# A change to a kernel

A Trainium2 kernel in raw Bass. Each change is traced through the code before it is run; then its result is given, and at the end why.

## The inputs

From the reference program:

~~~python
kernel_name = 'mk_decoder_preln_d1_seqx_r4_2af991'
~~~

The reference program's inputs, by name, type and shape:

~~~text
x: float32 [4, 512, 512]
ctx_2048: float32 [4, 64, 512]
L0_attn_Wq: float32 [2048, 512]
L0_attn_Wk: float32 [2048, 512]
L0_attn_Wv: float32 [2048, 512]
L0_attn_Wa: float32 [16, 512]
L0_attn_Wb: float32 [16, 512]
L0_attn_Wg: float32 [2048, 512]
L0_attn_Wo: float32 [512, 2048]
L0_attn_cw_q: float32 [2048, 4]
L0_attn_cb_q: float32 [2048]
L0_attn_cw_k: float32 [2048, 4]
L0_attn_cb_k: float32 [2048]
L0_attn_cw_v: float32 [2048, 4]
L0_attn_cb_v: float32 [2048]
L0_attn_A_log: float32 [16]
L0_attn_dt_bias: float32 [16]
L0_attn_norm_w: float32 [2048]
L0_xattn_Wq: float32 [512, 512]
L0_xattn_bq: float32 [512]
L0_xattn_Wkv: float32 [512, 1024]
L0_xattn_bkv: float32 [1024]
L0_xattn_Wp: float32 [512, 512]
L0_xattn_bp: float32 [512]
L0_ffn_ln1_w: float32 [512]
L0_ffn_ln2_w: float32 [512]
L0_ffn_wq: float32 [512, 2048]
L0_ffn_wk: float32 [512, 512]
L0_ffn_wv: float32 [512, 512]
L0_ffn_wo: float32 [2048, 512]
L0_ffn_qnorm_w: float32 [2048]
L0_ffn_knorm_w: float32 [512]
L0_ffn_router_w: float32 [512, 8]
L0_ffn_router_bias: float32 [8]
L0_ffn_wg: float32 [8, 512, 256]
L0_ffn_wu: float32 [8, 512, 256]
L0_ffn_wd: float32 [8, 256, 512]
~~~

## The kernel

This version passes the check below. Parts that the changes do not touch are left out, as marked.

~~~python
from contextlib import ExitStack
import concourse.bass as bass
from concourse import mybir
ALU = mybir.AluOpType
ACT = mybir.ActivationFunctionType
AX = mybir.AxisListType
F32 = mybir.dt.float32
F32R = mybir.dt.float32r
BF16 = mybir.dt.bfloat16
P = 128
B, SEQ, DIM = 4, 512, 512
TOK = B * SEQ
TILES = TOK // P
# ... lines 14 to 26 left out
def second(ap, m):
    return ap.rearrange("p b (g two m) -> p b g two m", two=2, m=m)[:, :, :, 1, :]
def first(ap, m):
# ... lines 30 to 35 stand in the diff
        nc.clear_and_free_semaphores(held)
        nc.all_engine_barrier()
    def sem(name):
        held.append(nc.alloc_semaphore(f"{prefix}_{name}"))
        return held[-1]
# ... lines 41 to 47 left out
def front(nc, x_dram, ctx_dram, X, A, const_dram, ids, parts, ptab, wo, wraw, kf, vi, vs, rows_dram):
    with ExitStack() as ctx:
        sem = semaphores(nc, ctx, "fr")
        def sb(n, s, d=F32):
            return ctx.enter_context(nc.sbuf_tensor(f"fr_{n}", s, d))
# ... lines 53 to 74 left out
        sums = sb("sums", [P, HEADS, TILES])
# ... lines 76 to 85 left out
        Z = [ctx.enter_context(nc.psum_tensor(f"fr_Z{k}", [P, DIM], F32)) for k in range(8)]
        psT = Z[0:2]
        psAB = Z[2][0:G2, :]
        psW = Z[3][:, 0:KT * G2].rearrange("p (k g) -> p k g", k=KT)
        psA = Z[3][:, 0:CH * G2].rearrange("p (c g) -> p c g", c=CH)
        psR = Z[3][:, 0:2 * P].rearrange("p (g n) -> p g n", g=2)
        psC = [Z[4 + k // 2][:, (k % 2) * KEYS:(k % 2 + 1) * KEYS] for k in range(KT)]
# ... lines 93 to 99 stand in the diff
        xn_done, turned, copied, lead_done, rest_done = (sem(x) for x in ("xn", "turned", "copied", "lead", "rest"))
        w_turned, w_copied = sem("w_turned"), sem("w_copied")
        ab_done, ab_copied, ab_turned, abt_copied = sem("ab_done"), sem("ab_copied"), sem("ab_turned"), sem("abt_copied")
# ... lines 103 to 108 left out
        def _(sp):
# ... lines 110 to 112 left out
            sp.dma_start(cst[:, :], const_dram[:, 0:3 * P]).then_inc(cst_in, 16)
            load_x(1)
            sp.dma_start(ids[0][:, :], const_dram[:, C_ID:C_ID + P]).then_inc(ids_in, 16)
# ... lines 116 to 119 left out
            sp.dma_start(ones[:, :], const_dram[:, C_ONE:C_ONE + P]).then_inc(small_in, 16)
# ... lines 121 to 144 left out
        def _(pe):
# ... lines 146 to 176 left out
            for k in range(KT):
                tr = pe.transpose(psW[:, k, :], wab[:, k * P:(k + 1) * P], cst[0:G2, 0:G2])
# ... lines 179 to 209 left out
            pe.matmul(psG[0], cst[:, C_UP:C_UP + P], ptab[:, :, P_LG:P_BETA], start=True, stop=True)
            pe.matmul(psG[1], ones[:, :], ptab[:, :, P_LG:P_BETA], start=True, stop=True)
            pe.matmul(psG[2], cst[:, C_GT:C_GT + P], ptab[:, :, P_LG:P_BETA], start=True, stop=True).then_inc(g_done, 1)
            pe.wait_ge(summed, 1)
            for g in range(2):
# ... lines 215 to 220 stand in the diff
            for b in range(B):
                act.wait_ge(var_done, (b + 1) * CH)
# ... lines 223 to 230 left out
                if b == 2:
                    for h in range(2):
                        act.wait_ge(cx_turned, h + 1)
                        nc.scalar.copy(cxT[:, 2 * h:2 * h + 2, :], Z[4 + h][:, :].rearrange("p (k n) -> p k n", k=2)).then_inc(cxT_ready, 1)
# ... lines 235 to 241 left out
            for j, col in enumerate((P_G, P_END, P_DEC)):
                ex = nc.scalar.activation(ptab[:, :, col:col + TILES], psG[j], ACT.Exp)
            ex.then_inc(astep, 1)
            nc.scalar.activation(beta[:], abt[:, :, :, HEADS:G2], ACT.Sigmoid).then_inc(astep, 1)
# ... lines 246 to 252 stand in the diff
                    pool.wait_ge(lead_done, b * KT + k + 1)
                    nc.gpsimd.tensor_tensor(parts[1][:, k, cols], xnT[:, k, cols], parts[0][:, k, cols].bitcast(F32),
                                            ALU.subtract).then_inc(rest_done, 1)
        @block.vector
        def _(dve):
# ... lines 258 to 272 left out
            for b in range(B):
# ... lines 274 to 290 left out
                if b == 0:
                    dve.wait_ge(w_turned, 1)
                    nc.vector.tensor_copy(wabT[:], psW).then_inc(w_copied, 1)
# ... lines 294 to 303 left out
            def all_heads(a):
                return a.rearrange("p t h -> p (t h)").unsqueeze(2).to_broadcast([P, KTL * XH, XD])
# ... lines 306 to 312 left out
            dt_all = dtb[:, :].unsqueeze(1).to_broadcast([P, B * CH, HEADS])
# ... lines 314 to 324 left out
            ea_all = ea[:, :].unsqueeze(1).to_broadcast([P, B * CH, HEADS])
# ... lines 326 to 344 left out
            nc.vector.tensor_copy(sums[:], psG[0]).then_inc(summed, 1)
            nc.vector.tensor_copy(ptab[:, :, P_LG:P_BETA], psG[0])
# ... lines 347 to 363 left out
def delta_heads(nc, ids, xn_parts, A, const_dram, ptab, wo, wraw, osq, og_dram, lo_dram, images_dram, rows_dram):
    with ExitStack() as ctx:
        sem = semaphores(nc, ctx, "gd")
        def sb(n, s, d=F32):
            return ctx.enter_context(nc.sbuf_tensor(f"gd_{n}", s, d))
# ... lines 369 to 402 left out
        R = sb("R", [P, B, P])
        U = sb("U", [P, B, P])
        S = sb("S", [P, B, P])
# ... lines 406 to 419 left out
        PJ = ctx.enter_context(nc.psum_tensor("gd_PJ", [P, 2, BN], F32))
        Bk = [ctx.enter_context(nc.psum_tensor(f"gd_B{k}", [P, B, P], F32)) for k in range(6)]
# ... lines 422 to 445 left out
        W_BANK = (0, 0, 1, 1)
# ... lines 447 to 459 left out
        def _(sp):
# ... lines 461 to 504 left out
            for j, col in enumerate((C_GT, C_LV + 64 * MERGE_AT)):
                sp.dma_start(cst[:, j * P:(j + 1) * P], const_dram[:, col:col + P]).then_inc(cst_in, 16)
# ... lines 507 to 540 left out
        def _(pe):
# ... lines 542 to 546 left out
            def project(j, cm, done):
                bank = PJ[:, W_BANK[j], :].rearrange("p (b t) -> p b t", b=B)
                for k in range(KT):
                    for wp, xp in ((1, 0), (0, 1), (0, 0)):
                        rhs = xn_parts[xp][:, k, :].rearrange("p (b c t) -> p c b t", b=B, c=CH)[:, cm]
                        mm = pe.matmul(bank, w_parts[wp][:, j, k, :], rhs,
# ... lines 553 to 556 left out
            def each(bank, lhs, rhs, done):
                for b in range(B):
                    mm = pe.matmul(bank[:, b, :], lhs[b], rhs[b], start=True, stop=True)
                mm.then_inc(done, 1)
            def turned(bank, x, done):
                for b in range(B):
                    tr = pe.transpose(bank[:, b, :], x[b], ident)
                tr.then_inc(done, 1)
            def slot(i, c, back, has1, has2, has3, more):
# ... lines 566 to 610 left out
                if has1:
# ... lines 612 to 615 left out
                    pe.wait_ge(k_pre, n + 3)
                    turn_weights(i + 1, JK)
                if back:
# ... lines 619 to 624 stand in the diff
                    each(Bk[4], k_c, k_c, kk_done)
                if back:
                    merge(1)
# ... lines 628 to 635 left out
                if has1:
# ... lines 637 to 647 left out
                if has1:
# ... lines 649 to 660 left out
                if has1:
# ... lines 662 to 672 left out
                if has1:
# ... lines 674 to 692 left out
            pe.wait_ge(w_copied, 1)
            project(JK, 0, k_proj)
            pe.wait_ge(w_copied, 2)
# ... lines 696 to 702 stand in the diff
                dve.wait_ge(w_lead, h * 4 + (j if n is None else n) + 1)
                lead, rest = (part[:, j].rearrange("p k n -> p (k n)") for part in w_parts)
                nc.vector.tensor_tensor(rest, PJ[:, W_BANK[j], :], lead.bitcast(F32), ALU.subtract).then_inc(w_copied, 1)
# ... lines 706 to 712 left out
            def slot(i, c, back, has1, has2, has3, more):
# ... lines 714 to 717 left out
                def masked(l):
# ... lines 719 to 722 left out
                    nc.vector.tensor_tensor(Y[:, l % 2], half[2], levels[:, 64 * l:64 * l + 64].unsqueeze(1).to_broadcast([P, B, P // 2]),
# ... lines 724 to 762 left out
                if has1:
# ... lines 764 to 768 left out
                if has2:
                    dve.wait_ge(kk_done, n + 3)
                    nc.vector.tensor_tensor(diag[:], Bk[4][:, :, :], ident.unsqueeze(1).to_broadcast([P, B, P]), ALU.mult).then_inc(kdiag, 1)
# ... lines 772 to 779 left out
                if has1:
                    tap(n + 1, parm, PQ, cur_a, (1, 2), q_tap)
                if has2:
# ... lines 783 to 788 left out
                    by = krn[:, :].unsqueeze(1).to_broadcast([P, 2, B])
# ... lines 790 to 854 left out
        def _(act):
# ... lines 856 to 858 left out
            def copy_pre(parm, j, w, cur, done):
                bank = PJ[:, W_BANK[w], :].rearrange("p (b t) -> p b t", b=B)
# ... lines 861 to 951 left out
        def _(pool):
# ... lines 953 to 966 left out
            def solve(m):
# ... lines 968 to 970 left out
                for j in range(1, STEPS):
# ... lines 972 to 974 left out
                    nc.gpsimd.tensor_tensor(prod[:, rows, 0:j], L16[:, rows, j:j + 1].to_broadcast(shape),
                                            T16[:, j:j + 1, 0:j].to_broadcast(shape), ALU.mult).then_inc(solving, 1)
# ... lines 977 to 980 left out
            def slot(i, c, back, has1, has2, has3, more):
# ... lines 982 to 986 left out
                if has3:
# ... lines 988 to 997 left out
                    nc.gpsimd.tensor_tensor(above[:, parm], gap[:], never[:, :].unsqueeze(1).to_broadcast([P, B, P]), ALU.add).then_inc(args_ready, 1)
# ... lines 999 to 1058 left out
def delta_out(nc, ids, A, X, x_dram, const_dram, osq, wo, kf, vi, vs, wp, kbd, vq, bqb, bpb, xres, rstd, mean, og_dram):
    with ExitStack() as ctx:
        sem = semaphores(nc, ctx, "go")
        def sb(n, s, d=F32):
            return ctx.enter_context(nc.sbuf_tensor(f"go_{n}", s, d))
# ... lines 1064 to 1074 left out
        psW = [ctx.enter_context(nc.psum_tensor(f"go_psW{k}", [P, DIM], F32)) for k in range(3)]
# ... lines 1076 to 1086 left out
        def tiles(eng, slot):
            for s in range(2):
                slot(s, 0, s, True)
            with eng.Fori(1, TILES // 2 - 1) as i:
                for s in range(2):
                    slot(i * 2 + s, i, s, True)
            slot(TILES - 2, TILES // 2 - 1, 0, True)
            slot(TILES - 1, TILES // 2 - 1, 1, False)
# ... lines 1095 to 1100 left out
        def _(sp):
# ... lines 1102 to 1110 left out
            def slot(t, i, s, nxt):
                if isinstance(t, int) and t >= TILES - 2:
# ... lines 1113 to 1118 left out
        def _(pool):
# ... lines 1120 to 1134 left out
            for g in range(GR):
                nc.gpsimd.tensor_tensor(wp[:, g, :], wp[:, g, :], vs[:, g:g + 1].to_broadcast([P, DIM]), ALU.mult).then_inc(scaled, 1)
            pool.wait_ge(scaled, GR)
        @block.tensor
        def _(pe):
            def turn_weights(q):
                for n in pieces(q):
# ... lines 1142 to 1144 left out
                    for h in range(QH):
                        tr = pe.transpose(psW[n % 3][:, h * P:(h + 1) * P], wo[:, j, (q * QH + h) * P:(q * QH + h + 1) * P], ident[:, :])
# ... lines 1147 to 1166 left out
            def slot(t, i, s, nxt):
# ... lines 1168 to 1170 left out
                for g in range(HQ):
                    if first_tile:
                        pe.wait_ge(copied, (g + 1) * KT)
                    product(t, s, g)
# ... lines 1175 to 1180 stand in the diff
                hs = slice(q * QH, (q + 1) * QH)
                nc.scalar.copy(og_parts[0][:, s, hs, :], ogt[:, s, hs, :]).then_inc(og_lead, 1)
            def leads(t, i, s):
# ... lines 1184 to 1193 left out
            for q in range(HQ):
                for n in pieces(q):
                    act.wait_ge(turned, n + 1)
                    nc.scalar.copy(wo_parts[0][piece(n)], psW[n % 3][:, :].rearrange("p (h n) -> p h n", h=QH)).then_inc(w_lead, 1)
# ... lines 1198 to 1201 left out
            act.wait_ge(var_done, TILES)
            nc.scalar.activation(rstd[:, :], mv[:, :, 1], ACT.Sqrt, bias=eps[:, 1:2]).then_inc(std_done, 1)
        @block.vector
        def _(dve):
# ... lines 1206 to 1221 left out
            for q in range(HQ):
                for n in pieces(q):
                    dve.wait_ge(w_lead, n + 1)
                    nc.vector.tensor_tensor(wo_parts[1][piece(n)], psW[n % 3][:, :].rearrange("p (h n) -> p h n", h=QH),
# ... lines 1226 to 1242 left out
            dve.wait_ge(stat_done, TILES)
            for t in range(TILES):
                nc.vector.bn_aggr(mv[:, t, :], stats[:, t, :]).then_inc(var_done, 1)
            dve.wait_ge(var_done, TILES)
# ... lines 1247 to 1249 left out
def stage_attn(nc, ids, I, const_dram, wo, kf, vi, vs, osq, og_dram, lo_dram, images_dram, rows_dram):
    A = {k[len("L0_attn_"):]: v for k, v in I.items() if k.startswith("L0_attn_")}
    X = {k[len("L0_xattn_"):]: v for k, v in I.items() if k.startswith("L0_xattn_")}
    with ExitStack() as ctx:
# ... lines 1254 to 1256 left out
        front(nc, I["x"], I["ctx_2048"], X, A, const_dram, ids, parts, ptab, wo, wraw, kf, vi, vs, rows_dram)
        delta_heads(nc, ids, parts, A, const_dram, ptab, wo, wraw, osq, og_dram, lo_dram, images_dram, rows_dram)
XH, XD = 16, 32
XS_STEP = 8 * TOK // TILES
XS_ROWS = 8 * TOK + P
ROW = DIM + 16
AT_ID, AT_FIRST, AT_SHARE = DIM, DIM + 1, DIM + 2
KEYS = 256
KTL = KEYS // P
GR = DIM // P
GH = XH // GR
QMAX, PMAX, SMIN = 127.0, 255.0, 1e-8
LN_PMAX = 5.541263545158426
def cross_tiles(nc, ids, X, xres, rstd, mean, wp, kbd, vq, bqb, bpb, ahead, xs_dram, out_dram):
    with ExitStack() as ctx:
        sem = semaphores(nc, ctx, "xt")
        def sb(n, s, d=F32):
            return ctx.enter_context(nc.sbuf_tensor(f"xt_{n}", s, d))
# ... lines 1275 to 1297 left out
        psS = [ctx.enter_context(nc.psum_tensor(f"xt_S{k}", [P, GH, KEYS], F32)) for k in range(2)]
# ... lines 1299 to 1326 left out
        def _(sp):
# ... lines 1328 to 1331 left out
            def slot(t, i, s, left):
                sp.dma_start(xs_dram[bass.ds(t * XS_STEP, XS_STEP), :].rearrange("(j p) d -> p j d", p=P),
                             blank[:, :].unsqueeze(1).to_broadcast([P, XS_STEP // P, ROW])).then_inc(blank_out, 16)
                sp.wait_ge(y_ready, t + 2)
                sp.dma_start(out_dram[bass.ds(t * P, P), :], y[:, s, :]).then_inc(out_done[s], 16)
            sp.wait_ge(blank_set, 2)
            sp.dma_start(xs_dram[XS_ROWS - P:XS_ROWS, :], blank[:, :]).then_inc(blank_out, 16)
            tiles(sp, slot)
            sp.wait_ge(blank_out, 16 * TILES + 16)
            if ahead:
                sp.wait_ge(ahead_in, 16 * len(ahead))
            for s in range(2):
                sp.wait_ge(out_done[s], 16 + 8 * TILES)
        @block.gpsimd
        def _(pool):
# ... lines 1347 to 1358 left out
        def _(pe):
# ... lines 1360 to 1376 left out
            def scores(t, par, g):
                for half in range(2):
                    cols = slice(half * DIM, (half + 1) * DIM)
                    for part in (1, 0):
                        mm = pe.matmul(psS[g % 2][:, :, :].rearrange("p h n -> p (h n)")[:, cols], qT[:, par, g, :],
# ... lines 1382 to 1410 left out
            def slot(t, i, s, left):
# ... lines 1412 to 1448 left out
                if prev:
                    project(t - 1, upper)
                values(t, 2)
# ... lines 1452 to 1463 stand in the diff
            pe.wait_ge(qT_ready, 1)
            turn_x(2)
            scores(0, 0, 0)
# ... lines 1467 to 1475 stand in the diff
                act.wait_ge(x_turned, t + 1)
                nc.scalar.copy(xT[:].rearrange("p k n -> p (k n)"), psT[:, :]).then_inc(xT_ready, 1)
# ... lines 1478 to 1480 left out
            def exps(t, s, g):
                act.wait_ge(nb_ready, t * GR + g + 1)
                for j in range(GH):
                    h = g * GH + j
                    ex = nc.scalar.activation(E[:, g % 2, j, :], psS[g % 2][:, j, :], ACT.Exp, scale=qs[:, s, h:h + 1],
# ... lines 1486 to 1512 left out
            copy_p(TILES - 1, 3)
            copy_oT(TILES - 1)
        @block.vector
        def _(dve):
# ... lines 1517 to 1540 left out
            def maxima(t, s, g):
                dve.wait_ge(s_sum, t * GR + g + 1)
                nc.vector.tensor_reduce(mx[:, g % 2, :], psS[g % 2][:, :, :], AX.X, ALU.max).then_inc(mx_ready, 1)
# ... lines 1544 to 1606 left out
DH = 128
KV = 4
# ... lines 1609 to 1619 left out
def self_project(nc, ids, F, x_dram, rope_dram, weights, xn_dram, qk_dram, v_dram, qk_last):
    with ExitStack() as ctx:
        sem = semaphores(nc, ctx, "sp")
        def sb(n, s, d=F32):
            return ctx.enter_context(nc.sbuf_tensor(f"sp_{n}", s, d))
# ... lines 1625 to 1648 left out
        spare = wq[:, :, :].rearrange("p k n -> p (k n)")
# ... lines 1650 to 1653 left out
        Bk = [ctx.enter_context(nc.psum_tensor(f"sp_B{k}", [P, DIM], F32)) for k in range(8)]
# ... lines 1655 to 1662 left out
        q_weighed, k_weighed, v_copied = sem("qweighed"), sem("kweighed"), sem("vcopied")
# ... lines 1664 to 1679 left out
        def _(sp):
# ... lines 1681 to 1684 left out
            def store_qk(b, c, done=None):
                cols = slice(c % CH * P, (c % CH + 1) * P)
                dst = qk_dram[bass.ds(b + c // CH, 1)].rearrange("o h p t -> p (o h) t")[:, :, cols]
                sp.dma_start(dst, qkT[c % 2]).then_inc(done or qk_out[c % 2], 16)
            def slot(t, b, c, head, left):
                s = c % 2
                if left > 0:
                    sp.wait_ge(xn_done, t + 2)
                    sp.dma_start(rows(xn_dram, b, c + 1), xn[:, 1 - s, :]).then_inc(xn_out[1 - s], 16)
# ... lines 1694 to 1698 left out
                sp.wait_ge(v_copied, t + 1)
                sp.dma_start(rows(v_dram, b, c), vt[:, s, :]).then_inc(v_out[s], 16)
            load(0, 0)
            sp.dma_start(ln1[:, :], F["ln1_w"].rearrange("(k p) -> p k", p=P), allow_slow_non_contiguous=True).then_inc(ln_in, 16)
            load(0, 1)
            sp.dma_start(qnw[:, :], F["qnorm_w"].partition_broadcast(P)).then_inc(cst_in, 16)
            sp.dma_start(knw[:, :], F["knorm_w"].partition_broadcast(P)).then_inc(cst_in, 16)
            sp.dma_start(rope[:, :, :, :], rope_dram.rearrange("(t p) a n -> p t a n", p=P)).then_inc(cst_in, 16)
            sp.wait_ge(xn_done, 1)
            sp.dma_start(xn_dram[0:P, :], xn[:, 0, :]).then_inc(xn_out[0], 16)
            load(0, 2)
            tiles(sp, slot)
            sp.wait_ge(r_copied, TILES * RT)
            store_qk(B - 1, CH - 1, qk_last)
            for s in range(2):
                for done in (xn_out, v_out):
                    sp.wait_ge(done[s], TILES // 2 * 16 + 16)
                sp.wait_ge(qk_out[s], TILES // 2 * 16 + 16 - 16 * ((CH - 1) % 2 == s))
        @block.tensor
        def _(pe):
# ... lines 1719 to 1723 left out
            def project(bank, s, j, ks, done, fresh=False):
                for k in ks:
                    if fresh:
                        pe.wait_ge(w_first, k + 1)
                    for hp, wp in ((1, 0), (0, 1), (0, 0)):
                        mm = pe.matmul(bank[:, :], h_parts[hp][:, s, k, :], w_parts[wp][:, k, j, :],
# ... lines 1730 to 1735 left out
            def turn_rotated(t, t_s, r):
                final = isinstance(t, int) and t == TILES - 1
# ... lines 1738 to 1748 left out
            def slot(t, b, c, head, left):
# ... lines 1750 to 1772 left out
                if not head:
                    turn_rotated(t - 1, 1 - s, 2)
                    pe.wait_ge(v_copied, t)
# ... lines 1776 to 1778 left out
                if not head:
                    turn_rotated(t - 1, 1 - s, 3)
# ... lines 1781 to 1791 stand in the diff
                if col > 0:
                    act.wait_ge(sq_done, t * RT + col)
# ... lines 1794 to 1806 left out
            def slot(t, b, c, head, left):
# ... lines 1808 to 1827 left out
                nc.scalar.copy(vt[:, s, :], Bk[5][:, :]).then_inc(v_copied, 1)
# ... lines 1829 to 1848 left out
            for r in range(RT):
                copy_rotated(TILES - 1, 1, r)
        @block.gpsimd
        def _(pool):
# ... lines 1853 to 1855 left out
            def slot(t, b, c, head, left):
# ... lines 1857 to 1863 left out
                for lo, hi in ((0, half), (half, ROT)):
                    src = (lo + half) % ROT
                    tt = nc.gpsimd.tensor_tensor(sw[:, hs, lo:hi], qk[s][:, hs, src:src + half],
                                                 rope[:, c, 1, lo:hi].unsqueeze(1).to_broadcast([P, n, half]), ALU.mult)
                tt.then_inc(swapped, 1)
                pool.wait_ge(swapped, t + 1)
                nc.gpsimd.tensor_tensor(qk[s][:, hs, 0:ROT], qk[s][:, hs, 0:ROT],
                                        rope[:, c, 0, :].unsqueeze(1).to_broadcast([P, n, ROT]), ALU.mult).then_inc(cosined, 1)
# ... lines 1872 to 1881 left out
        def _(dve):
# ... lines 1883 to 1903 left out
            def scale_h(t):
                dve.wait_ge(h_turned, t + 2)
                nc.vector.tensor_tensor(hT[:, :, :], Bk[6][:, :].rearrange("p (k n) -> p k n", k=KT),
                                        ln1[:, :].unsqueeze(2).to_broadcast([P, KT, P]), ALU.mult).then_inc(h_scaled, 1)
            def slot(t, b, c, head, left):
# ... lines 1909 to 1934 left out
                if left == 0:
# ... lines 1936 to 1943 left out
                    nc.vector.tensor_tensor(qk[s][:, hs, 0:ROT], qk[s][:, hs, 0:ROT],
                                            rope[:, c, 0, :].unsqueeze(1).to_broadcast([P, SHARED, ROT]), ALU.mult).then_inc(last_cosined, 1)
# ... lines 1946 to 1975 left out
class Route:
    def __init__(self, nc, ctx):
        def sb(n, s, d=F32):
            return ctx.enter_context(nc.sbuf_tensor(f"ro_{n}", s, d))
# ... lines 1980 to 1983 left out
        sem = semaphores(nc, ctx, "ro")
# ... lines 1985 to 1994 left out
        self.row_i = sb("row_i", [P, 2, TILES], I32)
# ... lines 1996 to 1999 left out
        self.used, self.after = sb("used", [P, 2, EXPERTS]), sb("after", [P, MT, EXPERTS])
# ... lines 2001 to 2008 left out
    def per_expert(self, v):
        return v.unsqueeze(1).to_broadcast(self.shape)
# ... lines 2011 to 2052 left out
def tile_owners(nc, then, R, lo, n):
    at, now = slice(lo, lo + n), R.after[:, lo:lo + n, :]
    then(nc.vector.tensor_tensor(now, R.used[:, 1].unsqueeze(1).to_broadcast([P, n, EXPERTS]), bc(R.order[:, 0:n], EXPERTS), ALU.is_le))
# ... lines 2056 to 2060 left out
def tile_rows(nc, then, R, lo, n):
    at, now = slice(lo, lo + n), R.after[:, lo:lo + n, :]
    then(nc.vector.tensor_tensor(now, now, R.gap[:, :].unsqueeze(1).to_broadcast([P, n, EXPERTS]), ALU.mult))
    then(nc.vector.tensor_reduce(R.first[:, at], now, AX.X, ALU.add))
    then(nc.vector.scalar_tensor_tensor(out=R.first[:, at], in0=R.order[:, 0:n], scalar=float(P), in1=R.first[:, at], op0=ALU.mult, op1=ALU.add))
    if lo > 0:
        then(nc.vector.scalar_tensor_tensor(out=R.first[:, at], in0=R.begun[:, 0:1].to_broadcast([P, n]), scalar=float(P), in1=R.first[:, at],
# ... lines 2068 to 2075 left out
def late_tiles(nc, then, R):
    round_tiles(nc, then, R, 63.5)
    then(nc.vector.tensor_tensor(R.whole[:, :], R.whole[:, :], R.begun[:, :], ALU.subtract))
    sum_tiles(nc, then, R)
    tile_owners(nc, then, R, EARLY, LATE)
    then(nc.vector.tensor_tensor(R.used[:, 0, 0:EXPERTS - 1], R.begun[:, 1:EXPERTS], R.begun[:, 0:EXPERTS - 1], ALU.subtract))
# ... lines 2082 to 2088 stand in the diff
            return ctx.enter_context(nc.sbuf_tensor(f"sa_{n}", s, d))
        ident, xt = R.ident, R.x1
        identb = sb("identb", [P, P], BF16)
# ... lines 2092 to 2106 left out
        Bk = [ctx.enter_context(nc.psum_tensor(f"sa_B{k}", [P, DIM], F32)) for k in range(8)]
# ... lines 2108 to 2129 left out
        def _(sp):
            def load_queries(b, g, lo=0, hi=QG, done=None):
                hs = slice(g * QG + lo, g * QG + hi)
                sp.dma_start(qT[:, hs, :], qk_dram[bass.ds(b, 1), hs].rearrange("o h p t -> p (o h) t")).then_inc(done or q_in[g], 16)
            def load_keys(b, lo=0, hi=KV, done=k_in):
                sp.dma_start(kT[:, lo:hi, :], qk_dram[bass.ds(b, 1), HEADS + lo:HEADS + hi].rearrange("o h p t -> p (o h) t")).then_inc(done, 16)
            def load_values(b):
                sp.dma_start(v[:, :, :], v_dram[cols(b), :].rearrange("(t p) d -> p t d", p=P)).then_inc(v_in, 16)
            def load_residual(b):
                sp.dma_start(xt[:, :, :], xn_dram[cols(b), :].rearrange("(t p) d -> p t d", p=P)).then_inc(x_in, 16)
            def load_base(r, i):
                sp.dma_start(R.hT[:, i % 2].rearrange("p k n -> p (k n)"), xb_dram[bass.ds(r * SEQ + i * P, P), :]).then_inc(xb_in[i % 2], 16)
            def batch(b, more):
                if b >= 1:
                    r = b - 1
                    if r == 0:
                        sp.wait_ge(qk_last, 16)
# ... lines 2147 to 2150 left out
                    for i in range(CH):
                        sp.wait_ge(base_added, r * CH + i + 1)
                        sp.dma_start(acc_dram[bass.ds(r * SEQ + i * P, P), :], xt[:, i, :]).then_inc(R.base_out, 16)
# ... lines 2154 to 2167 left out
            sp.dma_start(ident[:, :], const_dram[:, C_ID:C_ID + P]).then_inc(cst_in, 16)
            sp.dma_start(neg[:, :], const_dram[:, C_NEG:C_NEG + P]).then_inc(cst_in, 16)
# ... lines 2170 to 2175 left out
            for g in range(HEADS // QG):
                if g >= 2:
                    sp.wait_ge(wo_ready, (g - 1) * QG)
                sp.dma_start(wo[:, g % 2], F["wo"].rearrange("(h p) n -> p h n", p=P)[:, g * QG:(g + 1) * QG, :]).then_inc(wo_in[g % 2], 16)
            for dst, col in ((R.upper, C_UP), (R.ones, C_ONE)):
                sp.dma_start(dst[:, :], const_dram[:, col:col + P]).then_inc(route_in, 16)
            sp.dma_start(R.rw[:, :, :], F["router_w"].rearrange("(k p) e -> p k e", p=P)).then_inc(route_in, 16)
            sp.dma_start(R.ln2[:, :], F["ln2_w"].rearrange("(k p) -> p k", p=P), allow_slow_non_contiguous=True).then_inc(route_in, 16)
            sp.dma_start(R.rb[:, :], F["router_bias"].partition_broadcast(P)).then_inc(route_in, 16)
# ... lines 2185 to 2187 left out
        def _(pe):
            def scores(b, h):
# ... lines 2190 to 2193 left out
                for r, (bank, tiles) in enumerate(S_BANKS):
                    pe.wait_ge(exp_done, n * 3 + r + 1)
                    for i, col in tiles:
                        w = (i + 1) * P
                        rows = slice(i * P, (i + 1) * P)
                        if i == 0:
                            pe.matmul(Bk[bank][:, col:col + w], qT[:, h, rows], kT[:, h // REP, 0:w], start=True, stop=False)
                        else:
                            for qp, kp in ((1, 0), (0, 1), (0, 0)):
                                pe.matmul(Bk[bank][:, col:col + w], q_parts[:, h % 2, qp, rows], k_parts[:, kp, h // REP, 0:w],
                                          start=(qp == 1), stop=False)
                        mm = pe.matmul(Bk[bank][:, col + i * P:col + w], identb[:, :], negb[:, :], start=False, stop=True)
                    mm.then_inc(s_sum, 1)
            def turn_p(n, par):
                pe.wait_ge(e_ready, n + 1)
                for r, (bank, keys) in enumerate(P_BANKS):
                    pe.wait_ge(pt_ready, n * 3 + r + 1)
                    for kk in keys:
                        col = PT_AT[kk] - PT_AT[keys[0]]
                        for i in range(kk, CH):
                            tr = pe.transpose(Bk[bank][:, col + (i - kk) * P:col + (i - kk + 1) * P],
                                              E[:, par, E_AT[i] + kk * P:E_AT[i] + (kk + 1) * P], ident[:, :])
                    tr.then_inc(p_turned, 1)
            def values(n, h):
                pe.wait_ge(pt_ready, n * 3 + 6)
                pe.wait_ge(o_ready, n + 1)
                kv = h // REP
                for kk in range(CH):
                    w = (CH - kk) * P
# ... lines 2223 to 2228 stand in the diff
                pe.wait_ge(h2_ready, r * CH + i + 1)
                for k in range(KT):
# ... lines 2231 to 2243 left out
            for b in range(B):
# ... lines 2245 to 2259 left out
                for h in range(HEADS):
# ... lines 2261 to 2272 left out
                    if b >= 1:
# ... lines 2274 to 2283 left out
                        elif h == 5:
                            route(b - 1, 2)
# ... lines 2286 to 2291 stand in the diff
                for r, (bank, tiles) in enumerate(S_BANKS):
                    act.wait_ge(nmax_ready, n * 3 + r + 1)
                    for i, col in tiles:
                        w = (i + 1) * P
                        ex = nc.scalar.activation(E[:, par, E_AT[i]:E_AT[i] + w], Bk[bank][:, col:col + w], ACT.Exp,
# ... lines 2297 to 2319 left out
            def square(r, i):
                if i == 0 and r == 0:
                    act.wait_ge(qk_last, 16)
# ... lines 2323 to 2368 left out
        def _(pool):
# ... lines 2370 to 2388 left out
            for r in range(B - 1):
# ... lines 2390 to 2395 left out
                else:
                    pool.wait_ge(qk_last, 16)
# ... lines 2398 to 2405 left out
                for j in range(2):
                    for i in range(CH):
                        n = r * CH + i
                        nc.gpsimd.indirect_dma_start(xs_dram, bass.IndirectOffsetOnAxis(R.row_i[:, j, n:n + 1], 0), R.h2[:, i, :], None).then_inc(R.sent, 16)
        @block.vector
        def _(dve):
# ... lines 2412 to 2456 left out
            def weigh_rows(r, i):
                dve.wait_ge(h_turned, r * CH + i + 1)
                nc.vector.tensor_tensor(R.hT[:, i % 2], Bk[i % 2][:, :].rearrange("p (k n) -> p k n", k=KT),
                                        R.ln2[:, :].unsqueeze(2).to_broadcast([P, KT, P]), ALU.mult).then_inc(hT_ready, 1)
# ... lines 2461 to 2516 left out
            split(0)
            for b in range(B):
# ... lines 2519 to 2525 stand in the diff
            return ctx.enter_context(nc.sbuf_tensor(f"ms_{n}", s, d))
        I32 = mybir.dt.int32
# ... lines 2528 to 2541 left out
        psG = [ctx.enter_context(nc.psum_tensor(f"ms_G{k}", [P, DIM], F32)) for k in range(2)]
# ... lines 2543 to 2557 left out
        turns = [psY[0], psY[1], bankA, psG[1]]
        route_hT = [R.hT[:, 0], R.hT[:, 1], rT[:, 0], rT[:, 1]]
        @block.sync
        def _(sp):
            def load_weights(e):
                for j, name in enumerate(("wg", "wu")):
                    sp.dma_start(wgu[:, e, :, j * INNER:(j + 1) * INNER], F[name][e].rearrange("(k p) n -> p k n", p=P)).then_inc(w_in[e], 16)
                sp.dma_start(wd[:, e, :, :], F["wd"][e].rearrange("(k p) n -> p k n", p=P)).then_inc(w_in[e], 16)
# ... lines 2566 to 2568 left out
            def load(j):
# ... lines 2570 to 2575 left out
                sp.dma_start(xr[:, j % SLOTS, :], xs_dram[bass.ds(at, P), :]).then_inc(xr_got[j % SLOTS], 16)
# ... lines 2577 to 2584 left out
            for i in range(CH):
                sp.dma_start(xb[:, i, :], xb_dram[(last * CH + i) * P:(last * CH + i + 1) * P, :]).then_inc(xb_in, 16)
# ... lines 2587 to 2591 left out
            for i in range(CH):
                sp.wait_ge(base_added, i + 1)
                sp.dma_start(acc_dram[(last * CH + i) * P:(last * CH + i + 1) * P, :], R.x1[:, i, :]).then_inc(base_out, 16)
# ... lines 2595 to 2597 left out
            flat = [t[0:TOK, :].rearrange("(p k) d -> p (k d)", p=P) for t in (out_dram, acc_dram)]
# ... lines 2599 to 2601 left out
        def _(pool):
# ... lines 2603 to 2613 left out
            def add(j):
# ... lines 2615 to 2618 left out
                nc.gpsimd.indirect_dma_start(acc_dram, bass.IndirectOffsetOnAxis(rows, 0), y[:, j % YS, :], None, compute_op=ALU.add).then_inc(summed, 16)
# ... lines 2620 to 2623 left out
            for j in range(2):
                for i in range(CH):
                    n = last * CH + i
                    nc.gpsimd.indirect_dma_start(xs_dram, bass.IndirectOffsetOnAxis(R.row_i[:, j, n:n + 1], 0), R.h2[:, i, :], None).then_inc(sent, 16)
# ... lines 2628 to 2632 left out
        def _(act):
# ... lines 2634 to 2648 left out
            for j in range(MT):
# ... lines 2650 to 2652 left out
                nc.scalar.activation(sg[:, :], psG[j % 2][:, 0:INNER], ACT.Silu).then_inc(silu_done, 1)
# ... lines 2654 to 2657 left out
        def _(pe):
# ... lines 2659 to 2692 left out
            def ranks_last():
                pe.wait_ge(chosen, 1)
                pe.matmul(psL[:, 1], R.ones[:, :], R.two[:], start=True, stop=True)
# ... lines 2696 to 2701 stand in the diff
                turn_last(i)
            for j in range(MT):
                pe.wait_ge(hT_ready, j + 1)
# ... lines 2705 to 2710 left out
                for k in range(KT):
                    mm = pe.matmul(psG[j % 2][:, :], hT[:, j % 2, k, :], wgu[:, bass.ds(e[j], 1), k, :].rearrange("p o n -> p (o n)"), start=(k == 0), stop=(k == KT - 1))
# ... lines 2713 to 2730 left out
        def _(dve):
# ... lines 2732 to 2742 left out
            def copy_rows(j):
# ... lines 2744 to 2746 left out
                nc.vector.tensor_tensor(hT[:, j % 2], psT[j % 2][:, :].rearrange("p (k n) -> p k n", k=KT),
                                        R.ln2[:, :].unsqueeze(2).to_broadcast([P, KT, P]), ALU.mult).then_inc(hT_ready, 1)
# ... lines 2749 to 2754 left out
            for i in range(CH):
                dve.wait_ge(h_turned, i + 1)
                nc.vector.tensor_tensor(route_hT[i], turns[i][:, :].rearrange("p (k n) -> p k n", k=KT),
                                        R.ln2[:, :].unsqueeze(2).to_broadcast([P, KT, P]), ALU.mult).then_inc(h_weighed, 1)
            for j in range(MT):
# ... lines 2760 to 2764 left out
                nc.vector.tensor_tensor(a[:, j % 2, :], psG[j % 2][:, INNER:2 * INNER], sg[:, :], ALU.mult).then_inc(a_ready, 1)
# ... lines 2766 to 2785 left out
def projections(nc, ctx):
    return [ctx.enter_context(nc.sbuf_tensor(f"f_{n}", [P, KT, w], F32)) for n, w in
            (("wq", HEADS * DH), ("wk", KV * DH), ("wv", KV * DH))]
def stage_self(nc, ids, I, x_dram, rope_dram, weights, xn_dram, qk_dram, v_dram, qk_last):
    F = {k[len("L0_ffn_"):]: v for k, v in I.items() if k.startswith("L0_ffn_")}
    self_project(nc, ids, F, x_dram, rope_dram, weights, xn_dram, qk_dram, v_dram, qk_last)
def build(nc, I, out):
    og_dram = nc.dram_tensor("gated_outputs", (HEADS * P, TOK), F32, kind="Internal").ap()
    qk_dram = nc.dram_tensor("turned_queries_keys", (B, HEADS + KV, DH, SEQ), F32, kind="Internal").ap()
    v_dram, xn_dram = (nc.dram_tensor(n, (TOK, DIM), F32, kind="Internal").ap() for n in ("values", "normalised"))
    xs_dram = nc.dram_tensor("expert_rows", (XS_ROWS, ROW), F32, kind="Internal").ap()
    acc_dram = nc.dram_tensor("sums", (TOK + P, DIM), F32, kind="Internal").ap()
    xb_dram = nc.dram_tensor("after_cross", (TOK, DIM), F32, kind="Internal").ap()
# ... lines 2799 to 2801 left out
    A = {k[len("L0_attn_"):]: v for k, v in I.items() if k.startswith("L0_attn_")}
    X = {k[len("L0_xattn_"):]: v for k, v in I.items() if k.startswith("L0_xattn_")}
    outer = ExitStack()
    qk_last = semaphores(nc, outer, "qk")("last")
    ids = (outer.enter_context(nc.sbuf_tensor("x_ident", [P, P], F32)), outer.enter_context(nc.sbuf_tensor("x_identb", [P, P], BF16)))
    with ExitStack() as ctx:
        held = ctx.enter_context(ExitStack())
        def kept(n, s, d=F32):
            return held.enter_context(nc.sbuf_tensor(f"x_{n}", s, d, side="right"))
        kf, vi, vs = kept("kf", [P, KTL, XH, XD]), kept("vi", [P, GR, KEYS], BF16), kept("vs", [P, GR])
        osq = kept("osq", [P, B, CH])
        with nc.sbuf_tensor("x_wo", [P, KT, HEADS * P], F32, side="right") as raw:
            wo = raw[:, :, :]
            stage_attn(nc, ids, I, I["const"], wo, kf, vi, vs, osq, og_dram, lo_dram, images_dram, rows_dram)
        kbd = kept("kbd", [P, 2, GR, GH * KEYS], F32R)
        xres = kept("xres", [P, TILES, DIM])
        wp, vq = kept("wp", [P, GR, DIM]), kept("vq", [P, KTL, DIM], BF16)
        bqb, bpb = kept("bqb", [P, DIM]), kept("bpb", [P, DIM])
        rstd, mean = kept("rstd", [P, TILES]), kept("mean", [P, TILES])
        delta_out(nc, ids, A, X, I["x"], I["const"], osq, wo, kf, vi, vs, wp, kbd, vq, bqb, bpb, xres, rstd, mean, og_dram)
        weights = projections(nc, ctx)
        ahead = [(w[:, :, :], I["L0_ffn_" + n].rearrange("(k p) n -> p k n", p=P)) for w, n in zip(weights, ("wq", "wk", "wv"))]
        cross_tiles(nc, ids, X, xres, rstd, mean, wp, kbd, vq, bqb, bpb, ahead, xs_dram, xb_dram)
        held.close()
        stage_self(nc, ids, I, xb_dram, I["rope"], weights, xn_dram, qk_dram, v_dram, qk_last)
# ... lines 2827 to 2834 stand in the diff
    r = np.arange(P)
    c = np.zeros((P, C_W), np.float32)
    c[:, C_ID:C_ID + P] = np.eye(P)
# ... lines 2838 to 2854 left out
def kernel(**inputs):
# ... lines 2856 to 2859 left out
    arrays, I = {}, {}
    def give(name, a):
        arrays[f"in_{name}"] = a
        I[name] = nc.dram_tensor(f"in_{name}", a.shape, mybir.dt.from_np(a.dtype), kind="ExternalInput").ap()
# ... lines 2864 to 2868 left out
    give("const", shape_constants())
    give("rope", rope_table())
    out = nc.dram_tensor("out", (TOK, DIM), F32, kind="ExternalOutput").ap()
    build(nc, I, out)
    got = run(nc, [arrays], core_ids=[0]).results[0]["out"]
    return got.reshape(B, SEQ, DIM)
~~~

## The check

Each version is built for the chip and then run in the instruction-level simulator with its race detector on. The run must end, and the outputs must be finite and agree with the reference within bounds. A version can fail by a data race, a semaphore race, a deadlock, NaN or inf, wrong values, a read of memory that it has not written, or a refusal by the build. The simulator fills memory that was never written with NaN and refuses most reads of bytes that still belong to an earlier tile. The race detector takes semaphore waits and drains, with what follows from them, as order. Queue order serves between TensorE's matmuls and transposes, except in the row-tile case below; on another engine it does not order a compute instruction's write after an earlier compute instruction's read, whatever the distance. It also counts as data races, when nothing orders them, two engines on one PSUM bank and 32-partition quadrant, reads included; two matmuls from different row tiles of one tiling mode into one bank and quadrant; and two Pool instructions in which different Q7 cores both read or both write the same 16 partitions, the cores being counted from each operand's start partition. A wait on an engine's compute instruction covers its earlier compute instructions. Most reads of SBUF or PSUM bytes last written under another tensor's name are refused, padding included.

## Change 1, to the kernel above

~~~diff
--- before.py
+++ after.py
@@ -30,6 +30,10 @@
     return ap.rearrange("p b (g two m) -> p b g two m", two=2, m=m)[:, :, :, 0, :]
 def bc(col, n):
     return col.unsqueeze(2).to_broadcast([col.shape[0], col.shape[1], n])
+def keep_busy(pe, bank, ids, n):
+    wide = ids[1][:, :].unsqueeze(1).to_broadcast([P, 4, P])
+    for _ in range(n):
+        pe.matmul(bank, ids[1][:, :], wide, start=True, stop=True)
 def semaphores(nc, ctx, prefix):
     held = []
     def release():
@@ -93,7 +97,7 @@
         psV = [Z[4 + g // 2][:, (g % 2) * KEYS:(g % 2 + 1) * KEYS] for g in range(GR)]
         psK = Z[6:8]
         psG = [Z[6 + j // 2][:, (j % 2) * 256:(j % 2 + 1) * 256].rearrange("p (h n) -> p h n", h=HEADS) for j in range(3)]
-        ids_in = sem("ids_in")
+        ids_in, ids_done = sem("ids_in"), sem("ids_done")
         cst_in, x_in, wab_in, small_in, par_in = sem("cst_in"), [sem("x_in0"), sem("x_in1")], sem("wab_in"), sem("small_in"), sem("par_in")
         cx_in, wk_in, wv_in, bias_in, w_in = (sem(x) for x in ("cx_in", "wk_in", "wv_in", "bias_in", "w_in"))
         eps_set, stat_done, var_done, std_done, rstd_done = (sem(x) for x in ("eps", "stat", "var", "std", "rstd"))
@@ -215,6 +219,8 @@
                 half = sums[:, g * (HEADS // 2):(g + 1) * (HEADS // 2), :].rearrange("p h n -> p (h n)")
                 tr = pe.transpose(psR[:, g, :], half, ident)
             tr.then_inc(sums_turned, 1)
+            pe.wait_ge(ids_done, 1)
+            keep_busy(pe, Z[0][:, :].rearrange("p (a n) -> p a n", a=4), ids, 6)
         @block.scalar
         def _(act):
             act.wait_ge(eps_set, 1)
@@ -246,7 +252,7 @@
         @block.gpsimd
         def _(pool):
             pool.wait_ge(ids_in, 16)
-            nc.gpsimd.tensor_copy(ids[1][:, :], ids[0][:, :])
+            nc.gpsimd.tensor_copy(ids[1][:, :], ids[0][:, :]).then_inc(ids_done, 1)
             for b in range(B):
                 cols = slice(b * SEQ, (b + 1) * SEQ)
                 for k in range(KT):
@@ -619,6 +625,8 @@
                     turn_inverse(0)
                     spread_rows(1)
                 if has2:
+                    if has1 and not back:
+                        keep_busy(pe, Bk[5][:, :, :], ids, 18)
                     pe.wait_ge(k_silu, n + 3)
                     if has1:
                         pe.wait_ge(lo_ready, n + 2)
@@ -696,7 +704,9 @@
             turn_weights(0, JG)
             pe.wait_ge(k_pre, 1)
             turn_weights(0, JV)
+            keep_busy(pe, Bk[5][:, :, :], ids, 16)
             slots(pe, slot, 2)
+            keep_busy(pe, Bk[5][:, :, :], ids, 8)
         @block.vector
         def _(dve):
             def rest_weights(h, j, n=None):
@@ -1175,6 +1185,7 @@
                     if first_tile and g + 2 < HQ:
                         turn_weights(g + 2)
             tiles(pe, slot)
+            keep_busy(pe, psW[0][:, :].rearrange("p (a n) -> p a n", a=4), ids, 10)
         @block.scalar
         def _(act):
             def lead(t, s, q):
@@ -1452,12 +1463,16 @@
                 turn_p(t, 3)
                 if left > 2:
                     turn_x(t + 3)
+            spare = psS[1][:, 0:2, :].rearrange("p a (c n) -> p (a c) n", c=2)
+            keep_busy(pe, spare, ids, 10)
             turn_x(0)
+            keep_busy(pe, spare, ids, 4)
             for k in range(KT):
                 pe.wait_ge(wq_in[k], 16)
                 queries(0, (k,))
             turn_x(1)
             pe.wait_ge(xT_ready, 2)
+            keep_busy(pe, spare, ids, 14)
             turn_q(0)
             pe.wait_ge(qf_ready, 1)
             queries(1, range(KT))
@@ -1467,9 +1482,13 @@
             scores(0, 0, 1)
             tiles(pe, slot)
             values(TILES - 1, 3)
+            spare = psS[1][:, 0:2, :].rearrange("p a (c n) -> p (a c) n", c=2)
+            keep_busy(pe, spare, ids, 4)
             turn_o(TILES - 1)
+            keep_busy(pe, spare, ids, 4)
             pe.wait_ge(y_ready, TILES)
             project(TILES - 1, range(GR))
+            keep_busy(pe, spare, ids, 12)
         @block.scalar
         def _(act):
             def copy_xT(t):
@@ -1781,11 +1800,17 @@
                 project(Bk[5], s, QN + 1, range(2, 4), v_sum)
                 if not head:
                     turn_rotated(t - 1, 1 - s, 4)
+            spare = [Bk[k][:, :].rearrange("p (a n) -> p a n", a=4) for k in (0, 5)]
+            keep_busy(pe, spare[0], ids, 28)
             turn_h(0)
+            keep_busy(pe, spare[0], ids, 10)
             tiles(pe, slot)
             pe.wait_ge(r_copied, (TILES - 1) * RT)
+            pe.wait_ge(v_copied, TILES)
+            keep_busy(pe, spare[1], ids, 10)
             for r in range(RT):
                 turn_rotated(TILES - 1, 1, r)
+            keep_busy(pe, spare[1], ids, 8)
         @block.scalar
         def _(act):
             def square(t, col, src):
@@ -2082,7 +2107,7 @@
     then(nc.vector.tensor_scalar(R.used[:, 0, EXPERTS - 1:EXPERTS], R.begun[:, EXPERTS - 1:EXPERTS], -1.0, None, ALU.mult))
     then(nc.vector.scalar_tensor_tensor(out=R.gap[:, :], in0=R.used[:, 0], scalar=float(P), in1=R.gap[:, :], op0=ALU.mult, op1=ALU.add))
     tile_rows(nc, then, R, EARLY, LATE)
-def self_attention(nc, F, R, const_dram, xn_dram, qk_dram, v_dram, xb_dram, acc_dram, xs_dram, qk_last):
+def self_attention(nc, ids, F, R, const_dram, xn_dram, qk_dram, v_dram, xb_dram, acc_dram, xs_dram, qk_last):
     with ExitStack() as ctx:
         sem = semaphores(nc, ctx, "sa")
         def sb(n, s, d=F32):
@@ -2223,6 +2248,7 @@
                     mm = pe.matmul(Bk[6 + h % 2][:, kk * P:SEQ], v[:, kk, kv * DH:(kv + 1) * DH], PT[:, h % 2, PT_AT[kk]:PT_AT[kk] + w],
                                    start=(kk == 0), stop=(kk == CH - 1), skip_group_check=True)
                 mm.then_inc(o_sum, 1)
+            keep_busy(pe, Bk[7][:, :].rearrange("p (a n) -> p a n", a=4), ids, 36)
             pe.wait_ge(cst_in, 32)
             pe.wait_ge(cst_ready, 1)
             def turn_rows(r, i):
@@ -2286,6 +2312,7 @@
                             route(b - 1, 3)
                         elif h == 9:
                             ranks(b - 1)
+            keep_busy(pe, Bk[7][:, :].rearrange("p (a n) -> p a n", a=4), ids, 8)
         @block.scalar
         def _(act):
             def exps(n, par):
@@ -2519,7 +2546,7 @@
                 batch(b, b + 1 < B)
 SLOTS = 12
 YS = 8
-def moe_sparse(nc, F, R, xb_dram, acc_dram, xs_dram, out_dram):
+def moe_sparse(nc, ids, F, R, xb_dram, acc_dram, xs_dram, out_dram):
     with ExitStack() as ctx:
         sem = semaphores(nc, ctx, "ms")
         def sb(n, s, d=F32):
@@ -2696,6 +2723,7 @@
                 pe.matmul(psL[:, 2], R.upper[:, :], R.two[:], start=True, stop=True).then_inc(ranked, 1)
             pe.wait_ge(R.owned, 1)
             e = [expert(0), expert(1)]
+            keep_busy(pe, psG[0][:, :].rearrange("p (a n) -> p a n", a=4), ids, 20)
             turn_rows(0)
             turn_rows(1)
             for i in range(CH):
@@ -2827,8 +2855,8 @@
     F = {k[len("L0_ffn_"):]: v for k, v in I.items() if k.startswith("L0_ffn_")}
     with ExitStack() as ctx:
         R = Route(nc, ctx)
-        self_attention(nc, F, R, I["const"], xn_dram, qk_dram, v_dram, xb_dram, acc_dram, xs_dram, qk_last)
-        moe_sparse(nc, F, R, xb_dram, acc_dram, xs_dram, out)
+        self_attention(nc, ids, F, R, I["const"], xn_dram, qk_dram, v_dram, xb_dram, acc_dram, xs_dram, qk_last)
+        moe_sparse(nc, ids, F, R, xb_dram, acc_dram, xs_dram, out)
     outer.close()
 def shape_constants():
     import numpy as np
~~~

### Trace

1. Hunks in order.
   - New `keep_busy(pe, bank, ids, n)`: n matmuls of `ids[1]` into a given bank, start and stop both set.
   - `front`: new semaphore `ids_done`; PE waits on it after the last transposes and writes Z[0] six times; the Pool copy increments it.
   - `delta_heads`: Bk[5] written 18 times in a slot with has2, has1 and not back; 16 before `slots`, 8 after.
   - `delta_out`: psW[0], 10 after `tiles`.
   - `cross_tiles`: first bank of psS[1], before and between the opening steps and around the last tile.
   - `self_project`: Bk[0] at the start, Bk[5] at the end, plus a wait on `v_copied`.
   - `self_attention`: Bk[7], 36 at the start, 8 at the end; signature gains `ids`.
   - `moe_sparse`: psG[0], 20 before `turn_rows(0)`; signature gains `ids`; both calls follow.

2. Operand legality. `ids[1]` is `x_identb`, [128,128] BF16 in SBUF. The stationary operand is 128 columns. The moving operand is `unsqueeze(1).to_broadcast([P, 4, P])`, 512 columns with step 0 in the middle dim, partitions still in dim 0. The output is [128,4,128] fp32 = 2048 bytes, one bank. The PSUM page of the Trainium skill allows at most 512 fp32 in one bank per matmul, which is met exactly. Both operands are bf16, so dtypes agree.

3. Shapes of each view. `Z[0]`, `psW[0]`, `psG[0]` and the `sp_`/`sa_` banks are [P, DIM=512]; a=4 gives n=128. `gd_B5` is [P, B=4, P=128] already. `psS[1][:, 0:2, :]` is [P,2,256]; splitting with c=2 gives (a c)=4, n=128, 2048 bytes from the tensor's start. psS[1] has GH=16/4=4 rows of 1024 bytes, two banks, and the view covers only the first.

4. Who writes `ids[1]`? `nc.gpsimd.tensor_copy(ids[1][:, :], ids[0][:, :]).then_inc(ids_done, 1)` writes all 128×128 after `ids_in` reaches 16. In `front`, PE has `pe.wait_ge(ids_done, 1)` before its read. That wait puts PE after the write, and every later `keep_busy` is later on PE. The tensor is entered in `outer`, closed after `moe_sparse`, so its bytes and its name persist. One increment, one waiter at value 1: no semaphore ambiguity. `ids_done` comes from `sem`, so it is held and cleared with the rest after PE has passed it.

5. Front, Z[0]. It is psT[0], used by the x transposes. Could a copy out of it still run? PE is past `pe.wait_ge(summed, 1)`, an increment from DVE after its earlier work, so any DVE reads of psT would be covered. ACT copies of psT are in left-out lines. The Pool split waits `lead_done` up to b*KT+k+1 = 16 and increments `rest_done`, and the alpha/beta products need those parts. psG[0] depends on ptab, made from abt, made from those products. The chain reaches back past the turned rows. psG lives in Z[6] and Z[7] and psR in Z[3], so the Exp reads by ACT are in other banks. The exact waits are unseen, but the dataflow orders them.

6. delta_heads, before `slots`. Earlier PE work is `turn_weights` and `project`. `project` writes PJ, and the rest copies read `PJ[:, W_BANK[j], :]`. Bk[5] seems untouched; the left-out turning lines are consistent with PJ through `rest_weights`.

7. delta_heads, inside the slot. Waits such as `k_silu, n + 3` and `kk_done, n + 3` place the first has2 slot at n=-2 (value 1). With back meaning n≥0, has1 without back occurs only at n=-1. For n=-2, has1 is false; kk goes to Bk[4]. For n=-1, the burst comes before the has1 products except those in lines 612 to 615. Does any earlier writer leave Bk[5] to a reader? Only the left-out lines can tell; what is printed shows Bk[4] and PJ busy there. Middle slots (back true) issue no burst, so loop trips are untouched.

8. delta_heads, the end. After the last slot, Bk[5] gets 8 writes. If Bk[5] carried that slot's last product, DVE or ACT could still be reading. Which product it carries is left out, so this stays a risk rather than a finding.

9. delta_out. psW[0] is read by ACT (`wo_parts[0]`) and DVE (`wo_parts[1]`). PE waits `copied, (g + 1) * KT` in the first tile before the products, which use both parts; DVE itself waits `w_lead, n + 1`. So both reads of every piece precede PE's first full tile. The burst follows all 16 tiles, and no printed line uses psW otherwise.

10. cross_tiles, opening. psS[1] has no earlier reader in this function; its first real writer is `scores(0, 0, 1)` on PE, in queue order, with start clearing the bits. The transposes and queries go elsewhere as printed (psT for x). Readers `maxima` and `exps` wait `s_sum` and `nb_ready` for real scores, so none meets a burst.

11. cross_tiles, ending. The last scores in psS[1] are t=15, g=3. `maxima` reads them first, nb depends on it, then `exps` reads them. PE has issued `turn_p(t, 3)` and `values(TILES - 1, 3)`, which need E of g=3, so both readers are finished. `turn_o` results are read from another tensor by the name seen (`copy_oT`), and `project` results are in another tensor too; the banks are partly left out.

12. self_project. At the start Bk[0] is fresh; `turn_h` output is Bk[6] by `scale_h`. At the end, Bk[5] holds the V product, read by `nc.scalar.copy(vt[:, s, :], Bk[5][:, :]).then_inc(v_copied, 1)`. Increments: one per tile, 16 in all; `pe.wait_ge(v_copied, TILES)` asks for 16, reachable since the sums and transposes that ACT needs from PE are already issued. No deadlock: ACT's `copy_rotated` for the last tile comes after. Bursts after the final `turn_rotated` would collide if the `final` variant places a turn in Bk[5]; those lines are left out.

13. self_attention. At the start Bk[7] has no user in this function, and the previous function ended with `nc.all_engine_barrier()`. `values` for h=1 overwrites it with kk=0 starting over all 512 columns. At the end, h=15 goes to Bk[6+1]=Bk[7]. Its reader is the copy of O^T; the output projection of head 15 must wait for that copy. The printed end of the PE loop has nothing after the h loop, so the projection sits in left-out lines inside it, and with it the wait. Whether a projection result itself ends in Bk[7] cannot be seen.

14. moe_sparse. `turns` uses psG[1], not psG[0]. The burst precedes PE's first product for j=0, and ACT and DVE read psG[0] only after it. `pe.wait_ge(R.owned, 1)` is before it, unchanged. Both new `ids` arguments match the signatures.

15. Weighing. No burst's output is consumed, so values stay as they were. The threat that remains is a bank conflict at a burst. The riskiest printed one, Bk[5] in self_project, is closed by `pe.wait_ge(v_copied, TILES)`; Bk[5] in delta_heads and Bk[7] in attention rest on unseen lines. The forecast is a pass, with a PSUM data race as the alternative.

Verdict before the run: it passes the check (chance of passing: 70 in 100).

### Result

The version passed the check. It also gave the right result on a Trainium2 chip.

## Why change 1 passed

A near version failed with a data race:

~~~text
RaceCondition: Single-core race (core 0)
READ(x_identb) without proper synchronization with prior op WRITE(x_identb) which is Pool instruction #5, but this READ is only synchronized with Pool instructions through #4.
Prior Instruction I-366 :  PL TensorCopy wait:S[fr_ids_in]>=16 out=[dt.bfloat16@x_identb_set:[[128, 128], [1, 128]]] in=[dt.float32@x_ident_set:[[128, 128], [1, 128]]] 
Current Instruction I-267 :  PE Matmult out=[dt.float32@fr_Z0_set:[[512, 128], [1, 512]]] in=[dt.bfloat16@x_identb_set:[[128, 128], [0, 4], [1, 128]], dt.bfloat16@x_identb_set:[[128, 128], [1, 128]]] start_tensor_calc=True stop_tensor_calc=True tile_size=(128, 128) tile_position=(0, 0) 
~~~

From that version to this one:

~~~diff
--- before.py
+++ after.py
@@ -98,5 +98,5 @@
         psK = Z[6:8]
         psG = [Z[6 + j // 2][:, (j % 2) * 256:(j % 2 + 1) * 256].rearrange("p (h n) -> p h n", h=HEADS) for j in range(3)]
-        ids_in = sem("ids_in")
+        ids_in, ids_done = sem("ids_in"), sem("ids_done")
         cst_in, x_in, wab_in, small_in, par_in = sem("cst_in"), [sem("x_in0"), sem("x_in1")], sem("wab_in"), sem("small_in"), sem("par_in")
         cx_in, wk_in, wv_in, bias_in, w_in = (sem(x) for x in ("cx_in", "wk_in", "wv_in", "bias_in", "w_in"))
@@ -220,4 +220,5 @@
                 tr = pe.transpose(psR[:, g, :], half, ident)
             tr.then_inc(sums_turned, 1)
+            pe.wait_ge(ids_done, 1)
             keep_busy(pe, Z[0][:, :].rearrange("p (a n) -> p a n", a=4), ids, 6)
         @block.scalar
@@ -252,5 +253,5 @@
         def _(pool):
             pool.wait_ge(ids_in, 16)
-            nc.gpsimd.tensor_copy(ids[1][:, :], ids[0][:, :])
+            nc.gpsimd.tensor_copy(ids[1][:, :], ids[0][:, :]).then_inc(ids_done, 1)
             for b in range(B):
                 cols = slice(b * SEQ, (b + 1) * SEQ)
~~~

The easiest place to break is the first read of `ids[1]` by TensorE, in `front`. Pool writes it with `nc.gpsimd.tensor_copy(ids[1][:, :], ids[0][:, :])`, and `keep_busy` reads it as both operands. The rule comes from the check's text: only waits and drains, with what follows from them, order two engines. The Trainium skill's architecture page also says engines run in parallel and synchronize only through semaphores.

The near version has the same copy and the same six matmuls, without `ids_done`. Its message names the pair: I-366, the Pool copy and Pool instruction #5, against I-267, the matmul into `fr_Z0`. The matmul was "only synchronized with Pool instructions through #4". The wait on `ids_in` orders Pool after the DMA; it gives PE nothing.

Here the copy carries `.then_inc(ids_done, 1)` and PE executes `pe.wait_ge(ids_done, 1)` before the burst. There is one increment and one wait at 1. Later bursts follow on PE, so they are covered too. The bursts' results are never consumed, so they can harm only through their banks. In `self_project`, `pe.wait_ge(v_copied, TILES)` protects the `Bk[5]` burst from the last V copy. The near version on a chip: not run.

The trace in hindsight. Step 4 decided it, closing the read of `ids[1]` with the `ids_done` wait. Step 5 is false where it routes order through Pool: "increments `rest_done`, and the alpha/beta products need those parts". Pool's subtractions follow the copy, so a wait on `rest_done` would have covered it, yet the message shows PE reaching only #4. The `Z[0]` order therefore comes by another path, whose waits are left out. Steps 6, 7, 8, 9, 11, 12 and 13 leaned partly on left-out lines; the pass settles, for the checker, their doubts over `Bk[5]` in `delta_heads`, the final rotated turns and `Bk[7]`. The chip run gave the right result.

To carry over. When filler matmuls are added, check that TensorE waits on the engine that wrote their operands, since a long dataflow chain may never touch that engine's write, and that each target bank's last reader is already waited for.
